# A change to a kernel

A Trainium2 kernel in Tile for eight cores. Each change is traced through the code before it is run; then its result is given, and at the end why.

## The inputs

From the reference program:

~~~python
kernel_name = 'mk_adj_ffn_d1_adj_r2_12a894'
_drawn_inputs = setup_float32
def setup_float32(seed: int=0):
    np.random.seed(seed)
    _w = jnp.asarray
    def _rec_inputs():
        import jax
        import jax.numpy as jnp
        _gk = jax.random.key(0)
        x = -0.0005207 + 1.001 * jax.random.normal(jax.random.fold_in(_gk, 1), (4096, 128), jnp.float32)
        _a = jax.random.bernoulli(jax.random.fold_in(_gk, 2), 0.00195312, (4096, 4096))
        _af = _a.astype(jnp.float32)
        adj = _af
        return (x, adj)
    x, adj = _rec_inputs()
    def _L0_gnn_setup():
        import jax, jax.numpy as jnp
        import numpy as np
        N, M, D = (4096, 4096, 128)
        GAMMA = 0.1
        NEG = -9000000000000000.0
        XAVIER_GAIN = 1.414
        key = jax.random.key(0)
        k1, k2, k3, k4, k5 = jax.random.split(key, 5)
        input1 = jax.random.normal(k1, (N, D), dtype=jnp.float32)
        input2 = jax.random.normal(k2, (M, D), dtype=jnp.float32)
        adj = (jax.random.uniform(k3, (N, M)) < 0.004).astype(jnp.float32)
        std = XAVIER_GAIN * float(np.sqrt(2.0 / (D + 1)))
        a1 = jax.random.normal(k4, (D, 1), dtype=jnp.float32) * std
        a2 = jax.random.normal(k5, (D, 1), dtype=jnp.float32) * std
        return {'input1': input1, 'input2': input2, 'adj': adj, 'a1': a1, 'a2': a2}
    _L0_gnn_all = _L0_gnn_setup()
    _L0_gnn_in = {k: v for k, v in _L0_gnn_all.items() if k in ('input2', 'a1', 'a2')}
    del _L0_gnn_all
    def _L0_ffn_setup():
        import jax, jax.numpy as jnp
        import numpy as np
        IN_CH = 128
        OUT_CH = 128
        key = jax.random.key(0)
        kx, kw, kb = jax.random.split(key, 3)
        x = jax.random.normal(kx, (8, 2048, IN_CH), dtype=jnp.float32)
        bound = 1.0 / np.sqrt(IN_CH)
        weight = jax.random.uniform(kw, (OUT_CH, IN_CH), dtype=jnp.float32, minval=-bound, maxval=bound)
        bias = jax.random.uniform(kb, (OUT_CH,), dtype=jnp.float32, minval=-bound, maxval=bound)
        return {'x': x, 'weight': weight, 'bias': bias}
    _L0_ffn_all = _L0_ffn_setup()
    _L0_ffn_in = {k: v for k, v in _L0_ffn_all.items() if k in ('weight', 'bias')}
    del _L0_ffn_all
    return {'x': x, 'adj': adj, 'L0_gnn_input2': _L0_gnn_in['input2'], 'L0_gnn_a1': _L0_gnn_in['a1'], 'L0_gnn_a2': _L0_gnn_in['a2'], 'L0_ffn_weight': _L0_ffn_in['weight'], 'L0_ffn_bias': _L0_ffn_in['bias']}
def setup_float32(seed=0):
    import zlib
    import numpy as np
    out = dict(_drawn_inputs(seed))
    spreads = {}
    factors = {'L0_ffn_bias': 3.466}
    for name, (base, spread) in spreads.items():
        noise = np.random.default_rng([zlib.crc32(name.encode()), seed]).standard_normal(out[name].shape)
        drawn = base * np.exp(spread * noise) if base else spread * noise
        out[name] = jnp.asarray(drawn.astype(out[name].dtype))
    for name, factor in factors.items():
        out[name] = (out[name] * factor).astype(out[name].dtype)
    return out
def setup_inputs():
    return {k: jnp.asarray(v).astype(jnp.bfloat16) for k, v in setup_float32(0).items()}
~~~

## The kernel

This version passes the check below.

~~~python
import math
import concourse.bass as bass
import concourse.tile as tile
from concourse import mybir
from concourse.masks import make_identity
BF = mybir.dt.bfloat16
F32 = mybir.dt.float32
I32 = mybir.dt.int32
ALU = mybir.AluOpType
ACT = mybir.ActivationFunctionType
AX = mybir.AxisListType
ET = mybir.EngineType
PSUM = bass.MemoryType.PSUM
N_IT = 4
N_JT = 32
LOG_SCALE = 72.0 * math.log(2.0)
LN_EPS = 1e-5
T_LIMIT = 20.0
RHO_LIMIT = 2.0 ** 25
NEG_BIG = -3.0e38
N_J1 = 24
POOL_U = range(24, 32)
HALVES = ((0, 0), (0, 1), (0, 2), (1, 0), (1, 1), (1, 2), (2, 0), (2, 1), (2, 2), (3, 0), (3, 1), (3, 2))
def input_shard_spec():
    return {
        "x": (("core_a", "core_b", "hbm"), None),
        "adj": (("core_a", "core_b", "hbm"), None),
    }
def kernel(tc, ins, outs):
    nc = tc.nc
    x, adj, vin = ins["x"], ins["adj"], ins["L0_gnn_input2"]
    a1, a2, wf, bias = ins["L0_gnn_a1"], ins["L0_gnn_a2"], ins["L0_ffn_weight"], ins["L0_ffn_bias"]
    out = outs[0]
    with (
        tc.tile_pool(name="const", bufs=1) as cp,
        tc.tile_pool(name="big", bufs=1) as bp,
        tc.tile_pool(name="work", bufs=2) as wp,
        tc.tile_pool(name="dram", bufs=1, space=bass.MemoryType.DRAM) as dp,
        tc.tile_pool(name="tp", bufs=3, space=PSUM) as tpp,
        tc.tile_pool(name="acc", bufs=1, space=PSUM) as accp,
        tc.tile_pool(name="misc", bufs=1, space=PSUM) as mp,
        tc.manual_schedule(engines={ET.PE, ET.DVE, ET.Activation, ET.SP, ET.Pool}),
    ):
        nc.scalar.preload_act_table_set("natural_log_exp_and_others")
        xs = cp.tile([128, N_IT, 128], BF, name="xs")
        nc.sync.dma_start(out=xs[:], in_=x[:, :].rearrange("(t p) d -> p t d", p=128))
        a1s = cp.tile([128, 1], BF, name="a1s")
        a2s = cp.tile([128, 1], BF, name="a2s")
        nc.scalar.dma_start(out=a1s[:], in_=a1[:, :])
        nc.scalar.dma_start(out=a2s[:], in_=a2[:, :])
        ws = cp.tile([128, 128], BF, name="ws")
        nc.scalar.dma_start(out=ws[:], in_=wf[:, :])
        bs = cp.tile([1, 128], BF, name="bs")
        nc.scalar.dma_start(out=bs[:], in_=bias[:].rearrange("(a d) -> a d", a=1))
        vr = [bp.tile([128, 4, 256], BF, name=f"vr{g}") for g in range(4)]
        ar = {(it, g): bp.tile([128, 1024], BF, name=f"ar{it}_{g}") for it, g in HALVES}
        a2h = bp.tile([128, 16, 256], BF, name="a2h")
        def load_v(g):
            if g < 3:
                nc.sync.dma_start(out=vr[g][:], in_=vin[g * 1024:(g + 1) * 1024, :].rearrange("(c p q) d -> p c (q d)", p=128, q=2))
            else:
                src = vin[3072:4096, :].rearrange("(r m f q) d -> r f m (q d)", r=4, m=4, q=2)
                for r in range(4):
                    nc.sync.dma_start(out=vr[g][r * 32:(r + 1) * 32], in_=src[r])
        def load_a(it, g):
            nc.sync.dma_start(out=ar[it, g][:], in_=adj[it * 128:(it + 1) * 128, g * 1024:(g + 1) * 1024])
        def load_a2():
            src = adj[:, 3072:4096].rearrange("(c p) (r f) -> r p c f", p=32, r=4)
            for r in range(4):
                nc.sync.dma_start(out=a2h[r * 32:(r + 1) * 32], in_=src[r])
        load_v(0)
        load_a(0, 0)
        load_v(1)
        load_v(2)
        load_v(3)
        for it, g in HALVES[1:9]:
            load_a(it, g)
        load_a2()
        for it, g in HALVES[9:12]:
            load_a(it, g)
        ones = cp.tile([128, 512], BF, name="ones")
        nc.vector.memset(ones[:], 1.0)
        nls = cp.tile([128, 1], F32, name="nls")
        nc.vector.memset(nls[:], -LOG_SCALE)
        epsc = cp.tile([128, 1], F32, name="epsc")
        nc.vector.memset(epsc[:], LN_EPS)
        tiny = cp.tile([128, 1], F32, name="tiny")
        nc.vector.memset(tiny[:], 1e-30)
        ident = cp.tile([128, 128], BF, name="ident")
        make_identity(nc, ident[:])
        identf = cp.tile([128, 128], F32, name="identf")
        make_identity(nc, identf[:])
        va = []
        for g in range(4):
            vg = bp.tile([128, 8, 130], BF, name=f"va{g}")
            nc.gpsimd.memset(vg[:, :, 128:130], 1.0)
            va.append(vg)
        wm = accp.tile([128, 512], F32, name="wm", tag="acc2")
        for _ in range(7):
            nc.tensor.matmul(wm[:], lhsT=ones[:, 0:128], rhs=ones[:], start=True, stop=True)
        ea = cp.tile([128, N_JT], F32, name="ea")
        eb = cp.tile([128, N_JT], F32, name="eb")
        t_all = cp.tile([128, N_JT], F32, name="t_all")
        tps = mp.tile([128, N_JT], F32, name="tps", tag="m")
        vq = [vr[g][:].rearrange("p c (q d) -> p (c q) d", q=2) for g in range(4)]
        tvs, vTs = {}, {}
        def v_trans(g):
            tvs[g] = tpp.tile([128, 1024], BF, name="tv", tag="tp")
            for b in range(8):
                nc.tensor.transpose(tvs[g][:, b * 128:(b + 1) * 128], vq[g][:, b, :], ident[:])
        def v_evac(g, on_act):
            vTs[g] = wp.tile([128, 1024], BF, name="vT")
            if on_act:
                nc.scalar.activation(vTs[g][:], tvs[g][:], ACT.Copy)
            else:
                nc.vector.tensor_copy(out=vTs[g][:], in_=tvs[g][:])
        def v_dot(g):
            for b in range(8):
                jt = g * 8 + b
                nc.tensor.matmul(tps[:, jt:jt + 1], lhsT=vTs[g][:, b * 128:(b + 1) * 128], rhs=a2s[:],
                                 start=(jt == 0), stop=(b == 7), skip_group_check=True)
        def v_exp(h):
            hs = slice(h * 16, (h + 1) * 16)
            nc.scalar.activation(ea[:, hs], tps[:, hs], ACT.Exp, bias=nls[:])
            nc.scalar.activation(eb[:, hs], tps[:, hs], ACT.Exp, bias=nls[:], scale=0.2)
        def v_aug(g):
            nc.gpsimd.tensor_copy(out=va[g][:, :, 0:128], in_=vq[g])
        aT = [bp.tile([128, N_J1, 128], BF, name=f"aT{it}") for it in range(N_IT)]
        aTx = bp.tile([128, N_JT - N_J1, 512], BF, name="aTx")
        tpa, accs = {}, {}
        def a_trans(k):
            src = ar[HALVES[k]][:].rearrange("p (c k q) -> p c q k", c=4, q=2)
            tpa[k] = tpp.tile([128, 1024], BF, name="tpa", tag="tp")
            for b in range(8):
                nc.tensor.transpose(tpa[k][:, b * 128:(b + 1) * 128], src[:, b // 2, b % 2, :], ident[:])
        def a_evac(k):
            it, g = HALVES[k]
            nc.scalar.activation(aT[it][:, g * 8:(g + 1) * 8, :].rearrange("p a b -> p (a b)"), tpa[k][:], ACT.Copy)
        def a_trans2():
            for b in range(8):
                m, q = b // 2, b % 2
                nc.vector.transpose(out=aTx[:, b, :], in_=a2h[:, :, 64 * m + q:64 * m + 64:2])
        def product(it, jts, lhs, reg, first, last):
            if it not in accs:
                accs[it] = accp.tile([128, 512], F32, name=f"acc{it}", tag=f"acc{it}")
            for jt in jts:
                nc.tensor.matmul(accs[it][:, reg * 256:reg * 256 + 129], lhsT=lhs(jt),
                                 rhs=va[jt // 8][:, jt % 8, 0:129],
                                 start=(first and jt == 0), stop=(last and jt == N_JT - 1), skip_group_check=True)
        def agg(k):
            it, g = HALVES[k]
            product(it, range(g * 8, g * 8 + 8), lambda jt: aT[it][:, jt, :], 0, True, True)
        def agg2(it):
            product(it, range(N_J1, N_JT), lambda jt: aTx[:, jt - N_J1, it * 128:(it + 1) * 128], 0, True, True)
        a1r = cp.tile([128, 128], BF, name="a1r")
        a1f = cp.tile([128, 1], F32, name="a1f")
        st = cp.tile([128, N_IT, 6], F32, name="st")
        mv = cp.tile([128, N_IT, 2], F32, name="mv")
        rs = cp.tile([128, N_IT], F32, name="rs")
        xn = cp.tile([128, N_IT, 128], BF, name="xn")
        xT = cp.tile([128, 512], BF, name="xT")
        rho = cp.tile([128, 512], BF, name="rho")
        chk = cp.tile([128, 2], F32, name="chk")
        s_bc = cp.tile([128, 512], F32, name="s_bc")
        xmb = cp.tile([128, N_IT, 128], F32, name="xmb")
        x0 = cp.tile([128, N_IT, 128], F32, name="x0")
        us = (bp.tile([128, N_J1, 512], BF, name="u1"), bp.tile([128, N_JT - N_J1, 512], BF, name="u2"))
        def u(jt):
            return us[jt // N_J1][:, jt % N_J1, :]
        def upper(jts):
            for jt in jts:
                eng = nc.gpsimd if jt in POOL_U else nc.vector
                eng.tensor_scalar(out=u(jt), in0=rho[:], scalar1=ea[:, jt:jt + 1], scalar2=eb[:, jt:jt + 1],
                                  op0=ALU.mult, op1=ALU.max)
        for t in range(N_IT):
            nc.vector.bn_stats(out=st[:, t, :], in_=xs[:, t, :])
        for t in range(N_IT):
            nc.vector.bn_aggr(out=mv[:, t, :], in_=st[:, t, :])
        nc.scalar.activation(rs[:], mv[:, :, 1], ACT.Ln, bias=epsc[:])
        nc.scalar.activation(rs[:], rs[:], ACT.Exp, scale=-0.5)
        nc.vector.tensor_copy(out=a1f[:], in_=a1s[:])
        nc.vector.tensor_scalar(out=a1r[:], in0=ones[:, 0:128], scalar1=a1f[:], scalar2=None, op0=ALU.mult)
        v_trans(0)
        v_evac(0, False)
        a_trans(0)
        a_evac(0)
        v_trans(1)
        v_dot(0)
        for g in range(4):
            v_aug(g)
        for t in range(N_IT):
            nc.vector.tensor_scalar(out=xn[:, t, :], in0=xs[:, t, :], scalar1=mv[:, t, 0:1], scalar2=rs[:, t:t + 1],
                                    op0=ALU.subtract, op1=ALU.mult)
        tx = tpp.tile([128, 1024], BF, name="tx", tag="tp")
        for t in range(N_IT):
            nc.tensor.transpose(tx[:, t * 128:(t + 1) * 128], xn[:, t, :], ident[:])
        nc.vector.tensor_copy(out=xT[:], in_=tx[:, 0:512])
        v_evac(1, False)
        v_trans(2)
        sp = accp.tile([128, 512], F32, name="sp", tag="acc3")
        nc.tensor.matmul(sp[:], lhsT=a1r[:], rhs=xT[:], start=True, stop=True)
        nc.scalar.activation(rho[:], sp[:], ACT.Exp, scale=0.8, accum_out=chk[:, 0:1])
        agg(0)
        v_dot(1)
        v_exp(0)
        v_evac(2, False)
        a_trans(1)
        a_evac(1)
        v_trans(3)
        v_dot(2)
        wst = cp.tile([128, 8], F32, name="wst")
        wc = cp.tile([128, 128], BF, name="wc")
        nc.vector.bn_stats(out=wst[:, 0:6], in_=ws[:])
        nc.vector.bn_aggr(out=wst[:, 6:8], in_=wst[:, 0:6])
        nc.vector.tensor_scalar(out=wc[:], in0=ws[:], scalar1=wst[:, 6:7], scalar2=None, op0=ALU.subtract)
        upper(range(0, 2))
        v_evac(3, False)
        a_trans(2)
        a_evac(2)
        v_dot(3)
        v_exp(1)
        nc.scalar.activation(t_all[:], tps[:], ACT.Copy)
        agg(1)
        upper(POOL_U)
        upper(range(2, 12))
        okc = cp.tile([128, 2], BF, name="okc")
        flag = cp.tile([1, 1], I32, name="flag")
        nc.vector.tensor_reduce(out=chk[:, 1:2], in_=t_all[:], axis=AX.X, op=ALU.max, apply_absolute_value=True)
        nc.vector.tensor_scalar(out=okc[:, 0:1], in0=chk[:, 1:2], scalar1=T_LIMIT, scalar2=None, op0=ALU.is_le)
        nc.vector.scalar_tensor_tensor(out=okc[:, 1:2], in0=chk[:, 0:1], scalar=RHO_LIMIT, in1=okc[:, 0:1],
                                       op0=ALU.is_le, op1=ALU.mult)
        upper(range(12, N_J1))
        wT = cp.tile([128, 128], BF, name="wT")
        bb = cp.tile([128, 128], F32, name="bb")
        misc = None
        n_h = len(HALVES)
        for k in range(3, n_h):
            a_trans(k)
            agg(k - 1)
            a_evac(k)
            if k == 8:
                nc.scalar.activation(s_bc[:], sp[:], ACT.Copy)
                misc = mp.tile([128, 512], F32, name="misc", tag="m")
                nc.tensor.matmul(misc[0:1, 0:1], lhsT=okc[:, 1:2], rhs=ones[:, 0:1], start=True, stop=False,
                                 skip_group_check=True)
                nc.tensor.matmul(misc[:, 128:256], lhsT=ones[0:1, 0:128], rhs=bs[:], start=False, stop=True,
                                 skip_group_check=True)
                nc.scalar.activation(bb[:], misc[:, 128:256], ACT.Copy)
                nc.vector.tensor_scalar(out=flag[:], in0=misc[0:1, 0:1], scalar1=127.5, scalar2=None, op0=ALU.is_lt)
        tw = tpp.tile([128, 1024], BF, name="tw", tag="tp")
        nc.tensor.transpose(tw[:, 0:128], wc[:], ident[:])
        nc.scalar.activation(wT[:], tw[:, 0:128], ACT.Copy)
        agg(n_h - 1)
        a_trans2()
        for it in range(N_IT):
            agg2(it)
        unsafe = nc.values_load(flag[0:1, 0:1], engines=[ET.DVE, ET.SP, ET.Activation], min_val=0, max_val=1)
        with tc.If(unsafe > 0):
            t_dram = dp.tile([4096], F32, name="t_dram")
            m_dram = dp.tile([512], F32, name="m_dram")
            with tc.tile_pool(name="slow", bufs=1) as fp:
                nc.sync.dma_start(out=t_dram[0:3072].rearrange("(c p q) -> p c q", p=128, q=2),
                                  in_=t_all[:, 0:N_J1].rearrange("p (c q) -> p c q", q=2))
                for r in range(4):
                    nc.sync.dma_start(
                        out=t_dram[3072 + 256 * r:3328 + 256 * r].rearrange("(m f q) -> f m q", m=4, q=2),
                        in_=t_all[r * 32:(r + 1) * 32, N_J1:N_JT].rearrange("p (m q) -> p m q", q=2))
                t_bc = fp.tile([128, 1024], F32, name="t_bc")
                rows = fp.tile([128, 1024], BF, name="rows")
                pen = fp.tile([128, 1024], F32, name="pen")
                mt = fp.tile([128, N_IT, 4], F32, name="mt")
                for g in range(4):
                    gs = slice(g * 1024, (g + 1) * 1024)
                    nc.sync.dma_start(out=t_bc[:], in_=t_dram[gs].rearrange("(a n) -> a n", a=1).broadcast_to([128, 1024]))
                    for it in range(N_IT):
                        nc.sync.dma_start(out=rows[:], in_=adj[it * 128:(it + 1) * 128, gs])
                        nc.vector.tensor_scalar(out=pen[:], in0=rows[:], scalar1=0.0, scalar2=NEG_BIG,
                                                op0=ALU.is_le, op1=ALU.mult)
                        nc.vector.tensor_tensor(out=pen[:], in0=pen[:], in1=t_bc[:], op=ALU.add)
                        nc.vector.tensor_reduce(out=mt[:, it, g:g + 1], in_=pen[:], axis=AX.X, op=ALU.max)
                mt2 = fp.tile([128, N_IT], F32, name="mt2")
                nc.vector.tensor_reduce(out=mt2[:], in_=mt[:], axis=AX.X, op=ALU.max)
                nc.sync.dma_start(out=m_dram[:].rearrange("(t p) -> p t", p=128), in_=mt2[:])
                m = fp.tile([128, 512], F32, name="m")
                nc.sync.dma_start(out=m[:], in_=m_dram[:].rearrange("(a n) -> a n", a=1).broadcast_to([128, 512]))
                nc.vector.tensor_tensor(out=m[:], in0=m[:], in1=s_bc[:], op=ALU.add)
                nc.vector.scalar_tensor_tensor(out=m[:], in0=m[:], scalar=0.2, in1=m[:], op0=ALU.mult, op1=ALU.max)
                for jt in range(N_JT):
                    z = fp.tile([128, 512], F32, name="z")
                    nc.vector.tensor_scalar(out=z[:], in0=s_bc[:], scalar1=t_all[:, jt:jt + 1], scalar2=None, op0=ALU.add)
                    nc.vector.scalar_tensor_tensor(out=z[:], in0=z[:], scalar=0.2, in1=z[:], op0=ALU.mult, op1=ALU.max)
                    nc.vector.tensor_tensor(out=z[:], in0=z[:], in1=m[:], op=ALU.subtract)
                    nc.vector.tensor_scalar(out=z[:], in0=z[:], scalar1=0.0, scalar2=-200.0, op0=ALU.min, op1=ALU.max)
                    nc.scalar.activation(u(jt), z[:], ACT.Exp, bias=nls[:])
        ys, qs = [], []
        for it in range(N_IT):
            qs.append(wp.tile([128, 2], F32, name="q", bufs=4))
            ys.append(wp.tile([128, 128], F32, name="y", bufs=4))
            nc.scalar.activation(ys[it][:], accs[it][:, 0:128], ACT.Copy, scale=0.9)
            nc.scalar.activation(qs[it][:, 0:1], accs[it][:, 128:129], ACT.Ln, scale=0.1, bias=tiny[:])
            nc.scalar.activation(qs[it][:, 0:1], qs[it][:, 0:1], ACT.Exp, scale=-1.0)
        for it in range(N_IT):
            nc.gpsimd.tensor_scalar(out=x0[:, it, :], in0=xs[:, it, :], scalar1=mv[:, it, 0:1], scalar2=None,
                                    op0=ALU.subtract)
            nc.gpsimd.tensor_tensor(out=ys[it][:], in0=ys[it][:], in1=x0[:, it, :], op=ALU.add)
            nc.gpsimd.tensor_scalar(out=xmb[:, it, :], in0=bb[:], scalar1=mv[:, it, 0:1], scalar2=None, op0=ALU.add)
        mine = bp.tile([128, N_IT, 128], BF, name="mine")
        every = bp.tile([128, N_IT, 1024], BF, name="every")
        w = [bp.tile([128, N_JT, 128], BF, name=f"w{it}") for it in range(N_IT)]
        def weights(it):
            nc.vector.tensor_tensor(out=w[it][:, 0:N_J1, :], in0=aT[it][:], in1=us[0][:, :, it * 128:(it + 1) * 128],
                                    op=ALU.min)
        def weights2(it):
            cs = slice(it * 128, (it + 1) * 128)
            nc.vector.tensor_tensor(out=w[it][:, N_J1:, :], in0=aTx[:, :, cs], in1=us[1][:, :, cs], op=ALU.min)
        def att(it, jts):
            product(it, jts, lambda jt: w[it][:, jt, :], 1, False, True)
        J1, J2 = range(N_J1), range(N_J1, N_JT)
        zs, fs, rss, svs, zTs = {}, {}, {}, {}, {}
        incs = []
        def epi_z(it):
            num, den = accs[it][:, 256:384], accs[it][:, 384:385]
            q = qs[it]
            nc.vector.tensor_scalar(out=q[:, 1:2], in0=den, scalar1=2.0 ** -110, scalar2=q[:, 0:1],
                                    op0=ALU.max, op1=ALU.mult)
            nc.vector.reciprocal(out=q[:, 1:2], in_=q[:, 1:2])
            z = zs[it] = wp.tile([128, 128], F32, name="z")
            nc.vector.scalar_tensor_tensor(out=z[:], in0=num, scalar=q[:, 1:2], in1=ys[it][:], op0=ALU.mult, op1=ALU.add)
            sv = svs[it] = wp.tile([128, 8], F32, name="sv")
            nc.vector.bn_stats(out=sv[:, 0:6], in_=z[:])
            nc.vector.bn_aggr(out=sv[:, 6:8], in_=sv[:, 0:6])
            nc.gpsimd.tensor_tensor(out=xmb[:, it, :], in0=z[:], in1=xmb[:, it, :], op=ALU.add)
        def epi_t(it):
            t = tpp.tile([128, 512], F32, name="zT", tag="tp")
            nc.tensor.transpose(t[:, 0:128], zs[it][:], identf[:])
            zT = zTs[it] = wp.tile([128, 128], BF, name="zTs")
            nc.scalar.activation(zT[:], t[:, 0:128], ACT.Copy)
            r = rss[it] = wp.tile([128, 1], F32, name="rr")
            nc.scalar.activation(r[:], svs[it][:, 7:8], ACT.Ln, bias=epsc[:])
            nc.scalar.activation(r[:], r[:], ACT.Exp, scale=-0.5)
        def epi_f(it):
            f = fs[it] = mp.tile([128, 512], F32, name="f", tag="m")
            nc.tensor.matmul(f[:, 0:128], lhsT=zTs[it][:], rhs=wT[:], start=True, stop=True)
        with tc.collective(replica_groups=[list(range(8))], shared_outs=[every[:]], sems=N_IT) as cc:
            def epi_o(it):
                nc.vector.scalar_tensor_tensor(out=mine[:, it, :], in0=fs[it][:, 0:128], scalar=rss[it][:],
                                               in1=xmb[:, it, :], op0=ALU.mult, op1=ALU.add)
                incs.append(cc.remote_dma_broadcast_einops(every[:, it], mine[:, it], remote_sem=cc.sems[it],
                                                           repeat="R (a b) f -> S (R a) (b f)", sizes={"a": 16, "b": 8}))
            weights(0)
            weights(1)
            weights2(0)
            weights(2)
            weights2(1)
            att(0, J1)
            att(1, J1)
            att(0, J2)
            epi_z(0)
            weights(3)
            att(2, J1)
            att(1, J2)
            epi_t(0)
            weights2(2)
            epi_z(1)
            weights2(3)
            att(3, J1)
            epi_f(0)
            epi_o(0)
            epi_t(1)
            att(2, J2)
            epi_z(2)
            epi_f(1)
            epi_o(1)
            att(3, J2)
            epi_t(2)
            epi_z(3)
            epi_f(2)
            epi_t(3)
            epi_o(2)
            epi_f(3)
            epi_o(3)
            for it in range(N_IT):
                cc.wait_inc(cc.sems[it], incs[it], acquire=[every[:, it]])
                nc.sync.dma_start(out=out[:, :].rearrange("(r t a b) d -> t r a (b d)", r=8, a=16, b=8)[it],
                                  in_=every[:, it])
~~~

## The check

Each version is built for the chip and then run in the instruction-level simulator with its race detector on. The run must end, and the outputs must be finite and agree with the reference within bounds. A version can fail by a data race, a semaphore race, a deadlock, NaN or inf, wrong values, a read of memory that it has not written, or a refusal by the build. The simulator fills memory that was never written with NaN and refuses most reads of bytes that still belong to an earlier tile. Tile gives a tile its slot at its first write; tiles of one tag take their slots in the order in which the code first writes them, while other ready work may be reordered; a deadlock over slots is found when the kernel is built. The race detector takes semaphore waits and drains, with what follows from them, as order. Queue order serves between TensorE's matmuls and transposes, except in the row-tile case below; on another engine it does not order a compute instruction's write after an earlier compute instruction's read, whatever the distance. It also counts as data races, when nothing orders them, two engines on one PSUM bank and 32-partition quadrant, reads included; two matmuls from different row tiles of one tiling mode into one bank and quadrant; and two Pool instructions in which different Q7 cores both read or both write the same 16 partitions, the cores being counted from each operand's start partition. A wait on an engine's compute instruction covers its earlier compute instructions. Most reads of SBUF or PSUM bytes last written under another tensor's name are refused, padding included.

## Change 1, to the kernel above

~~~diff
--- before.py
+++ after.py
@@ -19,8 +19,8 @@
 RHO_LIMIT = 2.0 ** 25
 NEG_BIG = -3.0e38
 N_J1 = 24
-POOL_U = range(24, 32)
-HALVES = ((0, 0), (0, 1), (0, 2), (1, 0), (1, 1), (1, 2), (2, 0), (2, 1), (2, 2), (3, 0), (3, 1), (3, 2))
+POOL_U = range(25, 32)
+HALVES = ((0, 0), (0, 1), (0, 2), (0, 3), (1, 0), (1, 1), (1, 2), (2, 0), (2, 1), (2, 2), (3, 0), (3, 1), (3, 2))
 def input_shard_spec():
     return {
         "x": (("core_a", "core_b", "hbm"), None),
@@ -51,10 +51,9 @@
         ws = cp.tile([128, 128], BF, name="ws")
         nc.scalar.dma_start(out=ws[:], in_=wf[:, :])
         bs = cp.tile([1, 128], BF, name="bs")
-        nc.scalar.dma_start(out=bs[:], in_=bias[:].rearrange("(a d) -> a d", a=1))
         vr = [bp.tile([128, 4, 256], BF, name=f"vr{g}") for g in range(4)]
         ar = {(it, g): bp.tile([128, 1024], BF, name=f"ar{it}_{g}") for it, g in HALVES}
-        a2h = bp.tile([128, 16, 256], BF, name="a2h")
+        a2h = bp.tile([128, 12, 256], BF, name="a2h")
         def load_v(g):
             if g < 3:
                 nc.sync.dma_start(out=vr[g][:], in_=vin[g * 1024:(g + 1) * 1024, :].rearrange("(c p q) d -> p c (q d)", p=128, q=2))
@@ -65,7 +64,7 @@
         def load_a(it, g):
             nc.sync.dma_start(out=ar[it, g][:], in_=adj[it * 128:(it + 1) * 128, g * 1024:(g + 1) * 1024])
         def load_a2():
-            src = adj[:, 3072:4096].rearrange("(c p) (r f) -> r p c f", p=32, r=4)
+            src = adj[128:512, 3072:4096].rearrange("(c p) (r f) -> r p c f", p=32, r=4)
             for r in range(4):
                 nc.sync.dma_start(out=a2h[r * 32:(r + 1) * 32], in_=src[r])
         load_v(0)
@@ -73,11 +72,14 @@
         load_v(1)
         load_v(2)
         load_v(3)
-        for it, g in HALVES[1:9]:
+        for it, g in HALVES[1:10]:
             load_a(it, g)
         load_a2()
-        for it, g in HALVES[9:12]:
+        for it, g in HALVES[10:]:
             load_a(it, g)
+        nc.sync.dma_start(out=bs[:], in_=bias[:].rearrange("(a d) -> a d", a=1))
+        warm = cp.tile([128, 128], BF, name="warm")
+        nc.vector.memset(warm[:], 1.0)
         ones = cp.tile([128, 512], BF, name="ones")
         nc.vector.memset(ones[:], 1.0)
         nls = cp.tile([128, 1], F32, name="nls")
@@ -96,8 +98,8 @@
             nc.gpsimd.memset(vg[:, :, 128:130], 1.0)
             va.append(vg)
         wm = accp.tile([128, 512], F32, name="wm", tag="acc2")
-        for _ in range(7):
-            nc.tensor.matmul(wm[:], lhsT=ones[:, 0:128], rhs=ones[:], start=True, stop=True)
+        for _ in range(28):
+            nc.tensor.matmul(wm[:, 0:128], lhsT=warm[:], rhs=warm[:], start=True, stop=True)
         ea = cp.tile([128, N_JT], F32, name="ea")
         eb = cp.tile([128, N_JT], F32, name="eb")
         t_all = cp.tile([128, N_JT], F32, name="t_all")
@@ -125,11 +127,15 @@
             nc.scalar.activation(eb[:, hs], tps[:, hs], ACT.Exp, bias=nls[:], scale=0.2)
         def v_aug(g):
             nc.gpsimd.tensor_copy(out=va[g][:, :, 0:128], in_=vq[g])
-        aT = [bp.tile([128, N_J1, 128], BF, name=f"aT{it}") for it in range(N_IT)]
-        aTx = bp.tile([128, N_JT - N_J1, 512], BF, name="aTx")
+        aT = [bp.tile([128, N_J1 if it else N_JT, 128], BF, name=f"aT{it}") for it in range(N_IT)]
+        aTx = bp.tile([128, N_JT - N_J1, 384], BF, name="aTx")
         tpa, accs = {}, {}
         def a_trans(k):
-            src = ar[HALVES[k]][:].rearrange("p (c k q) -> p c q k", c=4, q=2)
+            src = ar[HALVES[k]][:]
+            if HALVES[k][1] < 3:
+                src = src.rearrange("p (c k q) -> p c q k", c=4, q=2)
+            else:
+                src = src.rearrange("p (r m f q) -> p m q r f", r=4, m=4, q=2)
             tpa[k] = tpp.tile([128, 1024], BF, name="tpa", tag="tp")
             for b in range(8):
                 nc.tensor.transpose(tpa[k][:, b * 128:(b + 1) * 128], src[:, b // 2, b % 2, :], ident[:])
@@ -151,7 +157,7 @@
             it, g = HALVES[k]
             product(it, range(g * 8, g * 8 + 8), lambda jt: aT[it][:, jt, :], 0, True, True)
         def agg2(it):
-            product(it, range(N_J1, N_JT), lambda jt: aTx[:, jt - N_J1, it * 128:(it + 1) * 128], 0, True, True)
+            product(it, range(N_J1, N_JT), lambda jt: aTx[:, jt - N_J1, it * 128 - 128:it * 128], 0, True, True)
         a1r = cp.tile([128, 128], BF, name="a1r")
         a1f = cp.tile([128, 1], F32, name="a1f")
         st = cp.tile([128, N_IT, 6], F32, name="st")
@@ -178,6 +184,10 @@
             nc.vector.bn_aggr(out=mv[:, t, :], in_=st[:, t, :])
         nc.scalar.activation(rs[:], mv[:, :, 1], ACT.Ln, bias=epsc[:])
         nc.scalar.activation(rs[:], rs[:], ACT.Exp, scale=-0.5)
+        wst = cp.tile([128, 1], F32, name="wst")
+        wc = cp.tile([128, 128], BF, name="wc")
+        nc.scalar.activation(wc[:], ws[:], ACT.Copy, scale=1.0 / 128.0, accum_out=wst[:])
+        nc.gpsimd.tensor_scalar(out=wc[:], in0=ws[:], scalar1=wst[:], scalar2=None, op0=ALU.subtract)
         nc.vector.tensor_copy(out=a1f[:], in_=a1s[:])
         nc.vector.tensor_scalar(out=a1r[:], in0=ones[:, 0:128], scalar1=a1f[:], scalar2=None, op0=ALU.mult)
         v_trans(0)
@@ -188,6 +198,9 @@
         v_dot(0)
         for g in range(4):
             v_aug(g)
+        for it in range(N_IT):
+            nc.gpsimd.tensor_scalar(out=x0[:, it, :], in0=xs[:, it, :], scalar1=mv[:, it, 0:1], scalar2=None,
+                                    op0=ALU.subtract)
         for t in range(N_IT):
             nc.vector.tensor_scalar(out=xn[:, t, :], in0=xs[:, t, :], scalar1=mv[:, t, 0:1], scalar2=rs[:, t:t + 1],
                                     op0=ALU.subtract, op1=ALU.mult)
@@ -208,11 +221,6 @@
         a_evac(1)
         v_trans(3)
         v_dot(2)
-        wst = cp.tile([128, 8], F32, name="wst")
-        wc = cp.tile([128, 128], BF, name="wc")
-        nc.vector.bn_stats(out=wst[:, 0:6], in_=ws[:])
-        nc.vector.bn_aggr(out=wst[:, 6:8], in_=wst[:, 0:6])
-        nc.vector.tensor_scalar(out=wc[:], in0=ws[:], scalar1=wst[:, 6:7], scalar2=None, op0=ALU.subtract)
         upper(range(0, 2))
         v_evac(3, False)
         a_trans(2)
@@ -238,7 +246,7 @@
             a_trans(k)
             agg(k - 1)
             a_evac(k)
-            if k == 8:
+            if k == 6:
                 nc.scalar.activation(s_bc[:], sp[:], ACT.Copy)
                 misc = mp.tile([128, 512], F32, name="misc", tag="m")
                 nc.tensor.matmul(misc[0:1, 0:1], lhsT=okc[:, 1:2], rhs=ones[:, 0:1], start=True, stop=False,
@@ -246,14 +254,11 @@
                 nc.tensor.matmul(misc[:, 128:256], lhsT=ones[0:1, 0:128], rhs=bs[:], start=False, stop=True,
                                  skip_group_check=True)
                 nc.scalar.activation(bb[:], misc[:, 128:256], ACT.Copy)
+                tw = tpp.tile([128, 1024], BF, name="tw", tag="tp")
+                nc.tensor.transpose(tw[:, 0:128], wc[:], ident[:])
+                nc.scalar.activation(wT[:], tw[:, 0:128], ACT.Copy)
                 nc.vector.tensor_scalar(out=flag[:], in0=misc[0:1, 0:1], scalar1=127.5, scalar2=None, op0=ALU.is_lt)
-        tw = tpp.tile([128, 1024], BF, name="tw", tag="tp")
-        nc.tensor.transpose(tw[:, 0:128], wc[:], ident[:])
-        nc.scalar.activation(wT[:], tw[:, 0:128], ACT.Copy)
         agg(n_h - 1)
-        a_trans2()
-        for it in range(N_IT):
-            agg2(it)
         unsafe = nc.values_load(flag[0:1, 0:1], engines=[ET.DVE, ET.SP, ET.Activation], min_val=0, max_val=1)
         with tc.If(unsafe > 0):
             t_dram = dp.tile([4096], F32, name="t_dram")
@@ -292,27 +297,23 @@
                     nc.vector.tensor_tensor(out=z[:], in0=z[:], in1=m[:], op=ALU.subtract)
                     nc.vector.tensor_scalar(out=z[:], in0=z[:], scalar1=0.0, scalar2=-200.0, op0=ALU.min, op1=ALU.max)
                     nc.scalar.activation(u(jt), z[:], ACT.Exp, bias=nls[:])
-        ys, qs = [], []
-        for it in range(N_IT):
-            qs.append(wp.tile([128, 2], F32, name="q", bufs=4))
-            ys.append(wp.tile([128, 128], F32, name="y", bufs=4))
+        ys, qs = {}, {}
+        def epi_y(it):
+            qs[it] = wp.tile([128, 2], F32, name="q", bufs=4)
+            ys[it] = wp.tile([128, 128], F32, name="y", bufs=4)
             nc.scalar.activation(ys[it][:], accs[it][:, 0:128], ACT.Copy, scale=0.9)
             nc.scalar.activation(qs[it][:, 0:1], accs[it][:, 128:129], ACT.Ln, scale=0.1, bias=tiny[:])
             nc.scalar.activation(qs[it][:, 0:1], qs[it][:, 0:1], ACT.Exp, scale=-1.0)
-        for it in range(N_IT):
-            nc.gpsimd.tensor_scalar(out=x0[:, it, :], in0=xs[:, it, :], scalar1=mv[:, it, 0:1], scalar2=None,
-                                    op0=ALU.subtract)
             nc.gpsimd.tensor_tensor(out=ys[it][:], in0=ys[it][:], in1=x0[:, it, :], op=ALU.add)
-            nc.gpsimd.tensor_scalar(out=xmb[:, it, :], in0=bb[:], scalar1=mv[:, it, 0:1], scalar2=None, op0=ALU.add)
         mine = bp.tile([128, N_IT, 128], BF, name="mine")
         every = bp.tile([128, N_IT, 1024], BF, name="every")
         w = [bp.tile([128, N_JT, 128], BF, name=f"w{it}") for it in range(N_IT)]
         def weights(it):
-            nc.vector.tensor_tensor(out=w[it][:, 0:N_J1, :], in0=aT[it][:], in1=us[0][:, :, it * 128:(it + 1) * 128],
-                                    op=ALU.min)
+            nc.vector.tensor_tensor(out=w[it][:, 0:N_J1, :], in0=aT[it][:, 0:N_J1, :],
+                                    in1=us[0][:, :, it * 128:(it + 1) * 128], op=ALU.min)
         def weights2(it):
-            cs = slice(it * 128, (it + 1) * 128)
-            nc.vector.tensor_tensor(out=w[it][:, N_J1:, :], in0=aTx[:, :, cs], in1=us[1][:, :, cs], op=ALU.min)
+            a = aT[0][:, N_J1:, :] if it == 0 else aTx[:, :, it * 128 - 128:it * 128]
+            nc.vector.tensor_tensor(out=w[it][:, N_J1:, :], in0=a, in1=us[1][:, :, it * 128:(it + 1) * 128], op=ALU.min)
         def att(it, jts):
             product(it, jts, lambda jt: w[it][:, jt, :], 1, False, True)
         J1, J2 = range(N_J1), range(N_J1, N_JT)
@@ -347,36 +348,46 @@
                                                in1=xmb[:, it, :], op0=ALU.mult, op1=ALU.add)
                 incs.append(cc.remote_dma_broadcast_einops(every[:, it], mine[:, it], remote_sem=cc.sems[it],
                                                            repeat="R (a b) f -> S (R a) (b f)", sizes={"a": 16, "b": 8}))
+            epi_y(0)
+            for it in range(N_IT):
+                nc.gpsimd.tensor_scalar(out=xmb[:, it, :], in0=bb[:], scalar1=mv[:, it, 0:1], scalar2=None, op0=ALU.add)
             weights(0)
             weights(1)
+            a_trans2()
+            weights(2)
             weights2(0)
-            weights(2)
             weights2(1)
+            weights(3)
             att(0, J1)
+            agg2(1)
+            epi_y(1)
             att(1, J1)
+            agg2(2)
+            agg2(3)
+            epi_y(2)
+            epi_y(3)
             att(0, J2)
             epi_z(0)
-            weights(3)
-            att(2, J1)
+            weights2(2)
             att(1, J2)
             epi_t(0)
-            weights2(2)
             epi_z(1)
             weights2(3)
-            att(3, J1)
+            att(2, J1)
             epi_f(0)
             epi_o(0)
             epi_t(1)
             att(2, J2)
-            epi_z(2)
             epi_f(1)
             epi_o(1)
+            epi_z(2)
+            att(3, J1)
+            epi_t(2)
             att(3, J2)
-            epi_t(2)
+            epi_f(2)
+            epi_o(2)
             epi_z(3)
-            epi_f(2)
             epi_t(3)
-            epi_o(2)
             epi_f(3)
             epi_o(3)
             for it in range(N_IT):
~~~

### Trace

1. Hunks in order.
- Constants: `POOL_U = range(25, 32)` (was 24 to 31); `HALVES` gains `(0, 3)`, 13 entries.
- The `bs` load leaves the scalar queue; `a2h` shrinks to `[128, 12, 256]`.
- `load_a2` reads `adj[128:512, 3072:4096]`.
- Loads split at `HALVES[1:10]` and `HALVES[10:]`; `bs` loads last on sync; new tile `warm`.
- 28 warm matmuls into `wm[:, 0:128]`, tag acc2.
- `aT[0]` gets 32 blocks, `aTx` 384 columns; `a_trans` gets a g = 3 view.
- `agg2` columns shift by 128.
- `wst`, `wc` move to ScalarE and Pool; `x0` moves earlier; the old bn_stats form is removed.
- The misc block runs at k == 6, with `tw` (tag tp) inside.
- `a_trans2` and `agg2` leave the place before the `If`.
- `epi_y` replaces the loop; `weights` and `weights2` get new slices; the tail is reordered.

2. `POOL_U`, and who writes each `u(jt)`. `upper` takes its engine from `jt in POOL_U`, but its blocks come only from the calls. Those are `upper(range(0, 2))`, `upper(POOL_U)`, `upper(range(2, 12))` and `upper(range(12, N_J1))`. `N_J1 = 24` is a context line. First call: 0, 1. Second: 25 to 31. Third: 2 to 11. Last: 12 to 23. Their union lacks jt = 24. Could a changed call lie between hunks? The offset is +8 after the hunk at old line 208 (+13, less 5 lines), and the next header, `-238 +246`, is also +8, so the lines between are as printed and no call covers 24.

3. Where block 24 lives: `u(24)` is `us[24 // 24][:, 24 % 24, :]`, which is `us[1][:, 0, :]`, 512 bf16 columns of `u2`. The only remaining writer is `nc.scalar.activation(u(jt), z[:], ACT.Exp, bias=nls[:])` under `tc.If(unsafe > 0)`. Is that branch taken? `a2` has standard deviation about 1.414·sqrt(2/129) ≈ 0.18, so t is a sum of 128 products with spread near 2 and a maximum near 8 over 4096 rows, below `T_LIMIT = 20.0`. The sum of 512 values exp(0.8 s), with s of similar spread, is thousands at most, far under 2^25. All 128 `okc` entries are 1, the count 128 is not below 127.5, `flag` is 0, and the branch is skipped.

4. The reader: `weights2(it)` takes `in1=us[1][:, :, it * 128:(it + 1) * 128]`, all eight blocks, for it = 0 through 3. Block 0 is jt = 24, read from bytes no executed instruction wrote. `u2` comes from `bp` with `bufs=1` and its own name, so no earlier contents under that name exist. The bytes hold the simulator's NaN fill. The first such read is `weights2(0)`; its output `w[0][:, 24, :]` feeds `att(0, J2)`. This is a certain fault on the normal path.

5. Layout of the `(0, 3)` half: column r·256 + m·64 + f·2 + q becomes, for b = 2m + q, partition r·32 + f. `vr[3]` puts the same row at partition r·32 + f, block 2m + q. b = 0 gives m = 0, q = 0; b = 5 gives m = 2, q = 1; b = 7 gives m = 3, q = 1. They agree. The sliced view is `[128, 4, 32]`, 128 columns. The Trainium skill's SBUF page describes an operand as partitions from dim 0 plus further step/count pairs, which this fits. What the builder's transpose helper asserts about rank is not printed.

6. `aTx`: 12 chunks of 32 rows is 384, equal to `aTx[:, b, :]`. Row 128 + 32c + p lands in column 32c + p, and it = 1 reads 0:128, it = 3 reads 256:384. it = 0 reads `aT[0][:, N_J1:, :]`, filled by `a_evac(3)`; `agg2(0)` is correctly absent, because `agg(3)` covers jt 24 to 31.

7. `wc` and `wst`: ScalarE forms ws/128 and accumulates it into fp32 `wst`, a mean per row. Pool then overwrites `wc` using `wst`; that same dependency orders the two writes. Pool operands are SBUF only. `wc` is complete before `tw` through the tracked dependency.

8. Does the misc block at k == 6 meet a cycle? PE waits for `okc` from DVE. DVE's earlier `upper` calls need only `rho`, `ea` and `eb`, produced before the loop. `misc` takes the slot of `tps` after the `t_all` copy. `tw` takes a tp slot whose occupant, `tpa[4]`, was copied by `a_evac(4)` earlier on ScalarE. `sp` in acc3 is read by the `s_bc` copy at k = 6, and acc3 is next written by `agg(10)` at k = 11. The `bs` load on sync waits on no compute, so PE gets it.

9. Accumulation bits: `epi_y(0)` reads columns 0:129 of acc0 after `agg(3)`; `att` writes 256:385 without start, where the start at jt 0 left the bits clear. For it = 1 to 3, `agg2` precedes `epi_y` and adds to columns 0:129. An ACT read of the acc1 bank beside `att(1, J1)` is one tensor, tracked by bank.

10. Tail queues. `z` and `sv` have two slots: `epi_z(2)` needs `epi_t(0)` done, which PE issues before `att(2, J1)`. `f` has one slot: `epi_f(2)` needs `epi_o(1)`, which DVE issues before `epi_z(2)`. `epi_z(3)` follows `epi_o(2)`, whose `epi_f(2)` is on PE after `att(3, J2)`; nothing there waits back on `epi_z(3)`. `xmb` is added on Pool before each `epi_z` uses it.

11. Space: `ar` and `aT[0]` grow 2048 bytes each, `a2h` and `aTx` shrink 2048 each, `warm` adds 256. Growth is small.

12. Weighing: steps 5 to 11 yield no definite fault; the helper's rank check in step 5 is the one unseen point. Step 4 is certain on every schedule: `weights2(0)` reads `us[1][:, 0, :]`, which nothing on the executed path writes. NaN downstream would be its consequence, and the unwritten read comes first. The forecast is a failure by a read of memory never written.

Verdict before the run: it reads memory that it has not written, or goes out of bounds (chance of passing: 3 in 100).

### Result

The version was refused by the build.

~~~text
AssertionError: matmul: the stationary operand (lhsT) lowers to [[1024, 128], [256, 4], [2, 32]], which must be a [K, M] pattern with exactly one free dimension (got 3 dims including the partition dim); slice or rearrange lhsT so its free dims merge (the compiler back end: "RHS AP can only have one free dimension")
~~~

## Trying a fix

The message gives the lhsT of a transpose as 128 partitions of row 1024 with free dims [256, 4] and [2, 32]. That is the g = 3 view that the change added to `a_trans`: for one (m, q), r steps 256 and f steps 2. They merge only if r steps 2 * 32 = 64. Step 5 found the order right but left the rank open. The repair can make r·32 + f one dimension. Loading the half in order (m r f q) puts it at column m * 256 + 2 * (r * 32 + f) + q, so the g < 3 view serves unchanged and needs no on-chip copy. Steps 2 to 4 found a second fault, also mended: no `upper` call covers jt = 24. `upper(range(12, N_J1 + 1))` gives that block to VectorE, as `POOL_U` intends.

~~~diff
--- before.py
+++ after.py
@@ -63,5 +63,10 @@
                     nc.sync.dma_start(out=vr[g][r * 32:(r + 1) * 32], in_=src[r])
         def load_a(it, g):
-            nc.sync.dma_start(out=ar[it, g][:], in_=adj[it * 128:(it + 1) * 128, g * 1024:(g + 1) * 1024])
+            if g < 3:
+                nc.sync.dma_start(out=ar[it, g][:], in_=adj[it * 128:(it + 1) * 128, g * 1024:(g + 1) * 1024])
+            else:
+                src = adj[it * 128:(it + 1) * 128, 3072:4096].rearrange("p (r m x) -> m p r x", r=4, m=4)
+                for m in range(4):
+                    nc.sync.dma_start(out=ar[it, g][:, m * 256:(m + 1) * 256].rearrange("p (r x) -> p r x", r=4), in_=src[m])
         def load_a2():
             src = adj[128:512, 3072:4096].rearrange("(c p) (r f) -> r p c f", p=32, r=4)
@@ -132,9 +137,5 @@
         tpa, accs = {}, {}
         def a_trans(k):
-            src = ar[HALVES[k]][:]
-            if HALVES[k][1] < 3:
-                src = src.rearrange("p (c k q) -> p c q k", c=4, q=2)
-            else:
-                src = src.rearrange("p (r m f q) -> p m q r f", r=4, m=4, q=2)
+            src = ar[HALVES[k]][:].rearrange("p (c k q) -> p c q k", c=4, q=2)
             tpa[k] = tpp.tile([128, 1024], BF, name="tpa", tag="tp")
             for b in range(8):
@@ -238,5 +239,5 @@
         nc.vector.scalar_tensor_tensor(out=okc[:, 1:2], in0=chk[:, 0:1], scalar=RHO_LIMIT, in1=okc[:, 0:1],
                                        op0=ALU.is_le, op1=ALU.mult)
-        upper(range(12, N_J1))
+        upper(range(12, N_J1 + 1))
         wT = cp.tile([128, 128], BF, name="wT")
         bb = cp.tile([128, 128], F32, name="bb")
~~~

Every stationary slice now has the single free pattern [2, 128]. Four DMAs fill the four disjoint 256-column blocks, each in runs of 64 elements, and block b = 2m + q still pairs with `vr[3]`. All 32 blocks of u are written. No tile grows. The remaining risk is a fault hidden behind the build refusal, such as the `wst` accumulation or the reordered tail; the queue order of both reads as free of a cycle. Chance of passing: 83 in 100.

The patched version passed the check.

The run confirms that the patched version builds and passes; it was not run on a chip. The patch removes the refused slice. It keeps the change except for the g = 3 view in `a_trans`, whose reordering moves into the load: the `(0, 3)` half now takes four DMAs in 128-byte runs. No run tested the `upper` hunk alone. "Every stationary slice now has the single free pattern [2, 128]" is true only of `a_trans`: `v_trans`, for one, has step 1. By the estimate in step 3 the `If` arm was skipped, so the run did not test it.

## Why change 1 failed

The builder's rule, which the message states, is that the stationary operand is a [K, M] pattern with exactly one free dimension. Before the change `HALVES` had no g = 3: that quarter went through `a_trans2` on VectorE, and every other half used the one-stride view.

The second fault has its own rule: every block that `weights2` reads needs a writer on the executed path. Before, `POOL_U` began at `N_J1`, so the `upper` calls left no gap.

On a chip. The build refuses this version, so no program exists and nothing reaches a chip.

The trace in hindsight. Step 5 formed the right shape, `[128, 4, 32]`, and called it a fit because a general operand takes several step/count pairs. It left the transpose helper's rank check as unseen, and step 12 repeated that; its statement that steps 5 to 11 yield no definite fault is false. The stationary operand's own limit was never considered, although the Trainium skill's TensorE page describes a transpose as a matmul with the data as one operand. Working out the steps would have shown the difference from the g < 3 slices.

Steps 2 to 4 hold by the code, but the unwritten read was never run: the build stopped first, and the patched version already gives block 24 a writer. Step 12 ranked that read first although a build refusal precedes any read.

To carry over. When a change gives a TensorE transpose or matmul a new rearranged stationary slice, write its step/count pairs and check that the free dims merge into one. A build check of this kind is met before any fault at run time.
